# A change to a kernel

A Trainium2 kernel in raw Bass. Each change is traced through the code before it is run; then its result is given, and at the end why.

## The inputs

The reference program's inputs, by name, type and shape:

~~~text
L0_attn_hidden_states: float32 [2, 2048, 256]
L0_attn_Wq: float32 [256, 256]
L0_attn_bq: float32 [256]
L0_attn_Wqa: float32 [256, 16]
L0_attn_bqa: float32 [16]
L0_attn_Wk: float32 [256, 256]
L0_attn_bk: float32 [256]
L0_attn_Wka: float32 [256, 16]
L0_attn_bka: float32 [16]
L0_attn_Wt: float32 [256, 256]
L0_attn_bt: float32 [256]
L0_ffn_norm_weight: float32 [256]
L0_ffn_router_w: float32 [8, 256]
L0_ffn_sw1: float32 [256, 1024]
L0_ffn_sb1: float32 [1024]
L0_ffn_sw2: float32 [1024, 256]
L0_ffn_sb2: float32 [256]
L0_ffn_ew1: float32 [8, 256, 1024]
L0_ffn_eb1: float32 [8, 1024]
L0_ffn_ew2: float32 [8, 1024, 256]
L0_ffn_eb2: float32 [8, 256]
~~~

## The kernel

This version passes the check below. Parts that the changes do not touch are left out, as marked.

~~~python
from contextlib import ExitStack
import numpy as np
import concourse.bass as bass
from concourse import mybir
ALU = mybir.AluOpType
ACT = mybir.ActivationFunctionType
F32 = mybir.dt.float32
F32R = mybir.dt.float32r
BF16 = mybir.dt.bfloat16
I32 = mybir.dt.int32
U32 = mybir.dt.uint32
X = mybir.AxisListType.X
P = 128
D, KD = 256, 2
H, MH = 1024, 8
E = 8
NH = 16
B, S = 2, 2048
T = B * S
NT = T // P
CH = 4
NC = NT // CH
GRP = [(0, 8), (8, 16), (16, 24), (24, 32)]
ZGRP = [(0, 8), (8, 16), (16, 24), (24, 32)]
ROWS = {"S": 4, "A": 4, "B": 2, "C": 1}
PATTERN = "BACABBACABACABBACABACACABAC"
NA, NBT, NCT = (PATTERN.count(k) for k in "ABC")
SLOTS = NA + NBT + NCT
UNITS = 4 * NA + 2 * NBT + NCT
ROW_B, ROW_C, ROW_END = 4 * NA * P, (4 * NA + 2 * NBT) * P, UNITS * P
SH = NT // 4
SA = 5
SZ = SH - SA
FIND = 2
CW = 72
NP = 2 * NT
PAIRS = 8
MAXU = T // P
W2 = KD * H
EPS_LN, EPS_RMS, EPS_W = 1e-5, 1e-8, 1e-6
SCALE = float(D // NH) ** -0.5
C_ID, C_TRI, C_ONE = 0, P, 2 * P
C_EYE = 3 * P
C_HM = C_EYE + KD * D
C_IOTA = C_HM + KD * NH
C_SCAN = C_IOTA + NT * E
C_THR = C_SCAN + E * NT
C_RHO = C_THR + E * MAXU
C_CUM = C_RHO + SLOTS * E
C_LANE = C_CUM + 3 * E
C_TILE = C_LANE + P
C_ROW = C_TILE + NP
C_HILO = C_ROW + 1
C_ALL = C_HILO + 1
A_WQT = 0
A_WQA = KD * D
A_WKA = A_WQA + KD * 32
A_BQ = A_WKA + KD * 32
A_BK = A_BQ + KD
A_RW = A_BK + KD
A_BQA = A_RW + KD * 32
A_BKA = A_BQA + 1
A_WQ = A_BKA + 1
A_WK, A_WT, A_WKT = A_WQ + KD * D, A_WQ + 2 * KD * D, A_WQ + 3 * KD * D
A_ALL = A_WKT + KD * D
def build(nc, x, consts, attn, norm, bt, wpack, b1pack, b2pack, out):
    with ExitStack() as ctx:
        def sb(name, shape, dt=F32):
            return ctx.enter_context(nc.sbuf_tensor(name, shape, dt))
        def ps(name, shape):
            return ctx.enter_context(nc.psum_tensor(name, shape, F32))
        def sem(name):
            return ctx.enter_context(nc.semaphore(name))
        zs = nc.dram_tensor("token_in", [T, D], F32).ap()
        ys = nc.dram_tensor("token_out", [2 * T, D], F32).ap()
        x_sb = sb("x_sb", [P, NT, D])
        with ExitStack() as experts:
            w3 = experts.enter_context(nc.sbuf_tensor("w3", [P, 2, W2], F32R))
        with ExitStack() as projection:
            xlow = projection.enter_context(nc.sbuf_tensor("xlow", [P, SH, KD, 512], F32R))
# ... lines 81 to 88 left out
        mrow = sb("mrow", [1, B, 32])
        top = sb("top", [P, 8, NT])
        posm = sb("posm", [P, E, NT])
        sel = posm[:].rearrange("p e t -> p (e t)")[:, 0:P]
# ... lines 93 to 105 left out
        pos = sb("pos", [P, 2, NT], U32)
        dst = sb("dst", [P, CW], U32)
        src = sb("src", [P, CW], U32)
        raw = sb("raw", [P, 2, W2])
        with ExitStack() as routing:
            routing.enter_context(nc.sbuf_tensor("two_slots", [P, 2, 2, W2], F32))
            unit_hot = [routing.enter_context(nc.sbuf_tensor(f"unit_hot{i}", [P, PAIRS, CW], BF16)) for i in range(2)]
            value_hot = [routing.enter_context(nc.sbuf_tensor(f"value_hot{i}", [P, PAIRS, 2, CW], BF16)) for i in range(2)]
            ones_hot = routing.enter_context(nc.sbuf_tensor("ones_hot", [P, NT * E], BF16))
            tri_hot = routing.enter_context(nc.sbuf_tensor("tri_hot", [P, 2, P], BF16))
# ... lines 116 to 122 left out
        with ExitStack() as routing:
            lane_hot = routing.enter_context(nc.sbuf_tensor("lane_hot", [P, 2, PAIRS, P], BF16))
        xin = sb("xin", [P, 2, 4, D])
        with ExitStack() as projection:
            projection.enter_context(nc.sbuf_tensor("mixes", [P, B, KD, D], F32))
            mhl = projection.enter_context(nc.sbuf_tensor("mhl", [P, 2, KD, D], F32R))
# ... lines 129 to 132 left out
        route = flat.rearrange("p (r n) -> p r n", r=8)
        pr, pr2, ra, oh1, oh2, oh = (route[:, i, :].rearrange("p (t e) -> p t e", e=E) for i in range(6))
        tot, inc = (route[:, i, :].rearrange("p (e t) -> p e t", e=E) for i in (6, 7))
        thr = route[:, 2, :].rearrange("p (e m) -> p e m", e=E)
# ... lines 137 to 142 left out
        with ExitStack() as early:
            z_sb = early.enter_context(nc.sbuf_tensor("z_sb", [P, NT, D], F32))
            att = early.enter_context(nc.sbuf_tensor("att", [P, A_ALL], F32))
            cpair = early.enter_context(nc.sbuf_tensor("cpair", [P, B, D], F32R))
            one2 = early.enter_context(nc.sbuf_tensor("one2", [P, P], F32R))
            stats = early.enter_context(nc.sbuf_tensor("stats", [P, NT, 6], F32))
            ssum, sdif, sm2, mean, var, vare, rstd, nmr = (
                early.enter_context(nc.sbuf_tensor(name, [P, NT], F32))
                for name in ("ssum", "sdif", "sm2", "mean", "var", "vare", "rstd", "nmr"))
            gk = early.enter_context(nc.sbuf_tensor("gk", [P, KD, B, 32], F32))
            pool_sb = early.enter_context(nc.sbuf_tensor("pool_sb", [P, B, KD, NH], F32))
# ... lines 154 to 157 left out
        RING = 4
# ... lines 159 to 188 left out
        def tiles_of(rows, a, z):
            b = a * B // NT
            return rows[b][:, a - b * NT // B:z - b * NT // B, :]
# ... lines 192 to 195 left out
        C_POOL, C_HEAD = 0, D
        C_FOLD, C_SB, C_SUM, C_MAX = 0, 2 * P, 2 * P, 3 * P
        def wide(ap, n):
            return ap.rearrange("p (o n) -> p o n", o=1).to_broadcast([ap.shape[0], P // n, n])
# ... lines 200 to 217 left out
        dve_step, pool_step = sem("dve_step"), sem("pool_step")
# ... lines 219 to 222 left out
        def by_batch(name):
            return [sem(f"{name}{b}") for b in range(B)]
# ... lines 225 to 246 left out
        NG = len(kinds)
# ... lines 248 to 250 left out
        L0 = [sum(2 * r for r in nrow[:g]) for g in range(NG + 1)]
        lows_before = [L0[g] + max(0, j - 2 if kinds[g] == "C" else j) for g in range(NG) for j in range(steps[g])]
        Q0 = [sum(nrow[:g]) for g in range(NG + 1)]
        use = [min(max(g - SA + 1, 0), SLOTS + 1) for g in range(NG)]
        nth = [kinds[:g].count(kinds[g]) for g in range(NG)]
        late_w1 = [g > 0 and kinds[g - 1] + kinds[g] == "CA" for g in range(NG)]
# ... lines 257 to 261 left out
        QX = Q0[SA + SLOTS] - Q0[SA]
# ... lines 263 to 267 left out
        def _(sp):
            def load_x(c):
                sp.dma_start(x_sb[:, c * CH:(c + 1) * CH, :],
                             tiles_of(x_rows, c * CH, (c + 1) * CH)).then_inc(x_loaded[c], 16)
# ... lines 272 to 286 left out
            def matrix(u, h, e):
                if u >= 1:
                    sp.wait_ge(w_lo[h], u)
                src = wpack[e] if isinstance(e, int) else wpack[bass.ds(e, 1)].rearrange("a p n -> (a p) n")
                sp.dma_start(raw[:, h, :], src[:, h * W2:(h + 1) * W2]).then_inc(raw_loaded[h], 16)
            def up_bias(u, e):
                one = b1pack[e] if isinstance(e, int) else b1pack[bass.ds(e, 1)].rearrange("a p n -> (a p) n")
                sp.dma_start(b1[:, u % 2, :], one).then_inc(b1_loaded[u % 2], 16)
            def down_bias(u, e):
                two = b2pack[e:e + 1, :] if isinstance(e, int) else b2pack[bass.ds(e, 1), :]
                sp.dma_start(b2[:, u % 2, :], two.to_broadcast([P, D])).then_inc(b2_loaded[u % 2], 16)
# ... lines 298 to 307 left out
            def store_rows(n):
                t = 2 * n
                sp.wait_ge(combined, 2 * n + 2)
                if t >= 4 * SA:
                    sp.wait_ge(out_done, Q0[SA + SLOTS] + t - 4 * SA + 2)
                sp.dma_start(tiles_of(out_rows, t, t + 2), x_sb[:, t:t + 2, :]).then_inc(out_stored, 16)
            def expert_id(j):
                return sp.value_load(eid[0:1, slot_of[j]:slot_of[j] + 1], min_val=0, max_val=E - 1)
# ... lines 316 to 348 left out
        def _(pool):
# ... lines 350 to 357 left out
            def gather(j, q):
                y = unit_of[j] + q
                if j >= 2:
                    pool.wait_ge(blkT_ps, j - 1)
                nc.gpsimd.indirect_dma_start(
                    xin[:, j % 2, q, :], None, zs, bass.IndirectOffsetOnAxis(src[:, y:y + 1], 0)
                ).then_inc(xin_loaded[j % 2], 16)
            def scatter(j, q):
                n = Q0[SA + j] - Q0[SA] + q
                y = unit_of[j] + q
                pool.wait_ge(out_done, Q0[SA + j] + q + 1)
                nc.gpsimd.indirect_dma_start(
                    ys, bass.IndirectOffsetOnAxis(dst[:, y:y + 1], 0), yo[:, n % 4, :], None,
                    bounds_check=2 * T - 1, oob_is_err=False
                ).then_inc(y_stored[n % 4], 16)
# ... lines 373 to 387 left out
            def busy(bank, n):
                for _ in range(n):
                    mm(bank, ident, cst[:, 0:256], start=True, stop=True)
# ... lines 391 to 437 left out
            def turn_max(b, r):
                pe.wait_ge(rowmax_ready[b], r + 1)
                nc.tensor.transpose(psD[0:1, b, 0:P], small[:, b, 1:2], ident).then_inc(rowmaxT_ps[b], 1)
            def spread_max(b, r):
                pe.wait_ge(headmax_ready[b], r + 1)
                for g in range(4):
                    last = mm(psD[32 * g:32 * g + 32, b, C_MAX:C_MAX + P], mrow[0:1, b, :], ones[0:1, 0:P],
                              start=True, stop=True)
                last.then_inc(max_ps[b], 1)
            def turn_probs(b, r):
                pe.wait_ge(prob_ready[b], r + 1)
                for j in range(4):
                    last = nc.tensor.transpose(psU[:, 2 + b, j * P:(j + 1) * P], prob[:, b, j * P:(j + 1) * P], ident)
                last.then_inc(probT_ps[b], 1)
            def pool_rows(b, r):
                pe.wait_ge(probT_ready[b], r + 1)
                for j in range(4):
                    for g in range(4):
                        mm(psD[32 * g:32 * g + 32, b, C_POOL:C_POOL + D], eT[:, b, j, g, :],
                           z_sb[:, b * (S // P) + 4 * g + j, :], start=(j == 0), stop=(j == 3))
                mm(psD[:, b, C_SUM:C_SUM + P], sel, small[:, b, 5:6].to_broadcast([P, P]), start=True, stop=True).then_inc(pooled_ps[b], 1)
            def turn_pooled(b, r):
                pe.wait_ge(pooled_div[b], r + 1)
                for k in range(KD):
                    last = nc.tensor.transpose(psD[:, b, C_POOL + k * P:C_POOL + (k + 1) * P],
                                               pooled[:, b, k * P:(k + 1) * P], ident)
                last.then_inc(pooledT_ps[b], 1)
            def project_pooled(b, r):
                pe.wait_ge(pooled_sb[b], r + 1)
                pe.wait_ge(att_loaded, 16)
                wmat = (wq, wk)[r]
                for n in range(KD):
                    for k in range(KD):
                        last = mm(psD[:, b, C_HEAD + n * P:C_HEAD + (n + 1) * P], wmat[:, k, n * P:(n + 1) * P],
                                  wide(pool_sb[:, b, k, :], NH), start=(k == 0), stop=(k == KD - 1))
                last.then_inc(headed_ps[b], 1)
# ... lines 474 to 521 left out
            def router(b):
                pe.wait_ge(zT_ready, (b + 1) * NT // 4)
                pe.wait_ge(rw_ready, 1)
                for k in range(KD):
                    for g in range(4):
                        n = 4 * b + g
                        last = mm(psD[32 * g:32 * g + 32, b, :], rwT[:, k, :], xT[:, n, k, :],
                                  start=(k == 0), stop=(k == KD - 1))
                last.then_inc(logits_ps, 1)
            def ranks():
                pe.wait_ge(onehot_ready, 1)
                mm(psT[:, 1, 0:NT * E], tri_hot[:, 0, :], ones_hot[:], start=True, stop=True)
                mm(psT[:, 1, NT * E:2 * NT * E], tri_hot[:, 1, :], ones_hot[:], start=True, stop=True).then_inc(rank_ps, 1)
            def turn(j):
                pe.wait_ge(xin_loaded[j % 2], 16 * rows_of_side[j])
                if j == 0:
                    pe.wait_ge(idx_ready, 1)
                for q in range(nrow[SA + j]):
                    for k in range(KD):
                        last = nc.tensor.transpose(psT[:, k, q * P:(q + 1) * P], xin[:, j % 2, q, k * P:(k + 1) * P], ident)
                last.then_inc(blkT_ps, 1)
            def find(i):
                pe.wait_ge(lane_hot_ready, i + 1)
                pe.wait_ge(value_hot_ready, i + 1)
                for n in range(PAIRS):
                    last = mm(psT[:, 0, 0:2 * CW], lane_hot[:, i % 2, n, :],
                              value_hot[i % 2][:, n].rearrange("p s c -> p (s c)"),
                              start=(i == 0 and n == 0), stop=(i == NP // PAIRS - 1 and n == PAIRS - 1))
                last.then_inc(found_ps, 1)
# ... lines 551 to 565 left out
            def turn_hidden(g):
                for j in range(2):
                    n = G0[g] + 2 + j
                    pe.wait_ge(hid_ready, n - 1)
                    for i in range(4):
                        last = nc.tensor.transpose(psU[:, n % 4, i * P:(i + 1) * P], hid[:, (n - 2) % 4, i * P:(i + 1) * P], ident)
                    last.then_inc(up_ps, 1)
# ... lines 573 to 610 left out
                    def rest(c):
                        if q == 0 and c * rows % 512 == 0:
                            pe.wait_ge(hlo_ready, L0[g] + c * rows // 512 + 1)
                        part = slice(c * rows + q * P, c * rows + (q + 1) * P)
                        return mm(acc[:, 1, :], hlo[:, part], whi[slot][:, c * D:(c + 1) * D], start=False, stop=(c == MH - 1))
# ... lines 616 to 752 left out
        def _(act):
            copy = ACT.Copy
            def rows_out(q):
                act.wait_ge(xnT_ps, q + 1)
                nc.scalar.activation(xT[:, q // 2, :, q % 2 * 256:(q % 2 + 1) * 256],
                                     psT[:, q % 2, :].rearrange("p (k n) -> p k n", k=KD),
                                     copy).then_inc(xnT_ready, 1)
            def normalise_odd(i):
                act.wait_ge(nmr_ready, i + 1)
                for t in [t for t in by_act if GRP[i][0] <= t < GRP[i][1]]:
                    nc.scalar.activation(z_sb[:, t, :], x_sb[:, t, :], ACT.Identity, bias=nmr[:, t:t + 1],
                                         scale=rstd[:, t:t + 1]).then_inc(xn_odd, 1)
            def z_rows(a, z):
                act.wait_ge(nmr2_ready, a // 8 + 1)
                for t in range(a, z):
                    nc.scalar.activation(z_sb[:, t, :], x_sb[:, t, :], ACT.Identity, bias=nmr[:, t:t + 1],
                                         scale=zscale[:, t:t + 1]).then_inc(z_odd if t % 2 else z_even, 1)
            def split_hi(h, u, slot):
                act.wait_ge(raw_loaded[h], 16 * (u + 1))
                for half in (slice(0, W2 // 2), slice(W2 // 2, W2)):
                    nc.scalar.activation(whi[slot][:, half], raw[:, h, half], copy).then_inc(w_hi[h], 1)
            def exponentials(b, r):
                act.wait_ge(bias_ready[b], r + 1)
                nc.scalar.activation(prob[:, b, :], psU[:, b, :], ACT.Exp, bias=small[:, b, 4:5], scale=SCALE,
                                     accum_out=small[:, b, 5:6]).then_inc(prob_ready[b], 1)
            def probs_out(b, r):
                act.wait_ge(probT_ps[b], r + 1)
                nc.scalar.activation(eT[:, b].rearrange("p i g h -> p (i g h)"), psU[:, 2 + b, :],
                                     copy).then_inc(probT_ready[b], 1)
            def pooled_out(b, r):
                act.wait_ge(rsum_ready[b], r + 1)
                nc.scalar.activation(pooled[:, b, :], psD[:, b, C_POOL:C_POOL + D], copy,
                                     scale=small[:, b, 6:7]).then_inc(pooled_div[b], 1)
            def mix_out(b):
                act.wait_ge(m_ps[b], 1)
                nc.scalar.activation(mhl[:, 0].rearrange("p k n -> p (k n)"), psU[:, b, :], copy).then_inc(m_ready[b], 1)
            def rows_high(n):
                act.wait_ge(xnT_ready, 2 * (n + 1))
                nc.scalar.activation(xhigh[n // 4][:, n % 4].rearrange("p k n -> p (k n)"),
                                     xT[:, n].rearrange("p k n -> p (k n)"), copy).then_inc(xhigh_ready, 1)
            def z_out(q):
                act.wait_ge(zT_ps, q + 1)
                for k in range(KD):
                    last = nc.scalar.activation(xT[:, q // 2, k, q % 2 * 256:(q % 2 + 1) * 256], psT[:, q % 2, k * 256:(k + 1) * 256],
                                                copy, scale=nw[:, k:k + 1])
                last.then_inc(zT_ready, 1)
            def logits_out(r):
                act.wait_ge(logits_ps, r + 1)
                nc.scalar.activation(lgT[:, r, :], psD[:, r, :], copy).then_inc(logits_sb, 1)
# ... lines 802 to 815 left out
            def rows_outs(first, end):
                for q in range(first, end):
                    rows_out(q)
            def z_outs(first, end):
                for q in range(first, end):
                    z_out(q)
# ... lines 822 to 883 left out
            def hidden(g):
                act.wait_ge(b1_loaded[use[g] % 2], 16 * (use[g] // 2 + 1))
                for j in range(steps[g]):
                    evict(g, j)
# ... lines 888 to 900 left out
            def row_values(i):
                act.wait_ge(unit_hot_ready, i + 1)
                nc.scalar.activation(value_hot[i % 2][:, :, 0, :], unit_hot[i % 2][:], copy,
                                     scale=cst[:, C_ROW:C_ROW + 1]).then_inc(value_hot_ready, 1)
            for r in range(2):
                act.wait_ge(lgT_ps, r + 1)
                nc.scalar.activation(
                    pr[:, r * 16:(r + 1) * 16, :].rearrange("p (g i) e -> p i g e", g=4),
                    psT[:, r, :].rearrange("p (i g e) -> p i g e", i=4, g=4)[:, :, :, 0:E],
                    ACT.Exp, scale=-1.0).then_inc(el_ready, 1)
# ... lines 911 to 948 left out
        def _(dve):
            count = [0]
            def link(ins):
                count[0] += 1
                ins.then_inc(dve_step, 1)
                dve.wait_ge(dve_step, count[0])
            V = nc.vector
# ... lines 956 to 970 left out
            def stats_of(c):
                if c >= 2:
                    dve.wait_ge(x_loaded[c], 16)
                for t in range(c * CH, (c + 1) * CH):
                    if c < 2:
                        dve.wait_ge(first_loaded[t // 2], 16)
                    last = V.bn_stats(stats[:, t, :], x_sb[:, t, :])
                return last
            def first_moments(i):
                a, z = GRP[i]
                link(stats_of(z // CH - 1))
                moments(a, z, False, var_ready)
            def offsets(i):
                a, z = GRP[i]
                dve.wait_ge(rstd_ready, i + 1)
                V.scalar_tensor_tensor(nmr[:, a:z], mean[:, a:z], -1.0, rstd[:, a:z],
                                       ALU.mult, ALU.mult).then_inc(nmr_ready, 1)
            def normalise_even(a, z):
                for t in [t for t in by_dve if a <= t < z]:
                    V.tensor_scalar(z_sb[:, t, :], x_sb[:, t, :], mean[:, t:t + 1], rstd[:, t:t + 1],
                                    ALU.subtract, ALU.mult).then_inc(xn_even, 1)
            def folded_query():
                dve.wait_ge(fold_ps, 1)
                V.tensor_copy(aq[:], psD[:, 0, C_FOLD:C_FOLD + KD * P].rearrange("p (k h) -> p k h", k=KD)[:, :, 0:32])
                for b in range(B):
                    last = V.tensor_tensor(small[:, b, 0:1], psD[:, 0, C_SB:C_SB + 1], att[:, A_BQA:A_BQA + 1], ALU.add)
                last.then_inc(aq_ready, 1)
            def helpers():
                link(V.tensor_reduce(own, ident.rearrange("p (g h) -> p h g", g=4), X, ALU.add))
                V.tensor_copy(sel.rearrange("p (g h) -> p g h", g=4),
                              own.rearrange("p (o h) -> p o h", o=1).to_broadcast([P, 4, 32]))
                for n in range(KD):
                    V.tensor_scalar(bqrep[:, n, :], ones[:, 0:32], att[:, A_BQ + n:A_BQ + n + 1], None, ALU.mult)
                V.tensor_copy(one2[:], ones)
            def row_max(b, r):
                dve.wait_ge(score_ps[b], r + 1)
                V.tensor_reduce(small[:, b, 1:2], psU[:, b, :], X, ALU.max).then_inc(rowmax_ready[b], 1)
            def head_max(b, r):
                dve.wait_ge(rowmaxT_ps[b], r + 1)
                V.tensor_reduce(mrow[0:1, b, :], psD[0:1, b, 0:P].rearrange("p (g h) -> p h g", g=4), X,
                                ALU.max).then_inc(headmax_ready[b], 1)
            def softmax_bias(b, r):
                dve.wait_ge(max_ps[b], r + 1)
                if r == 0:
                    dve.wait_ge(aq_ready, 1)
                else:
                    dve.wait_ge(key_ready[b], 1)
                link(V.tensor_tensor(small[:, b, 2:3], psD[:, b, C_MAX:C_MAX + 1], small[:, b, 0:1], ALU.add))
                link(V.tensor_tensor(small[:, b, 3:4], small[:, b, 0:1], small[:, b, 2:3], ALU.subtract))
                V.tensor_scalar(small[:, b, 4:5], small[:, b, 3:4], SCALE, None, ALU.mult).then_inc(bias_ready[b], 1)
            def first_lo(h, n):
                half = slice(n * W2 // 2, (n + 1) * W2 // 2)
                dve.wait_ge(w_hi[h], n + 1)
                last = V.tensor_tensor(wlo[h][:, half], raw[:, h, half], whi[h][:, half].bitcast(F32), ALU.subtract)
                if n:
                    last.then_inc(w_lo[h], 1)
            def reciprocal_sum(b, r):
                dve.wait_ge(pooled_ps[b], r + 1)
                V.reciprocal(small[:, b, 6:7], psD[:, b, C_SUM:C_SUM + 1]).then_inc(rsum_ready[b], 1)
            def add_groups(b, r):
                dve.wait_ge(pooledT_ps[b], r + 1)
                V.tensor_reduce(pool_sb[:, b], psD[:, b, C_POOL:C_POOL + D]
                                .rearrange("p (k g h) -> p k h g", k=KD, g=4)[:, :, 0:NH, :], X,
                                ALU.add).then_inc(pooled_sb[b], 1)
            def own_head(b, r):
                dve.wait_ge(headed_ps[b], r + 1)
                link(V.tensor_tensor(dtmp[:, b], psD[:, b, C_HEAD:C_HEAD + KD * P].rearrange("p (n h) -> p n h", n=KD)[:, :, 0:NH],
                                     hm, ALU.mult))
                link(V.tensor_reduce(dred[:, b, :], dtmp[:, b], X, ALU.add))
            def pooled_query(b):
                own_head(b, 0)
                link(V.tensor_tensor(pq[:, b, :], dred[:, b, :], att[:, A_BQ:A_BQ + KD], ALU.add))
                for n in range(KD):
                    last = V.tensor_scalar(gk[:, n, b, :], wka[:, n, :], pq[:, b, n:n + 1], None, ALU.mult)
                last.then_inc(gk_ready[b], 1)
            def folded_key(b):
                dve.wait_ge(key_ps[b], 1)
                V.tensor_copy(bk_[:, b], psD[:, b, C_FOLD:C_FOLD + KD * P].rearrange("p (k h) -> p k h", k=KD)[:, :, 0:32])
                V.tensor_tensor(small[:, b, 0:1], psD[:, b, C_SB:C_SB + 1], att[:, A_BKA:A_BKA + 1],
                                ALU.add).then_inc(key_ready[b], 1)
# ... lines 1051 to 1059 left out
            def bias_row(b):
                dve.wait_ge(crow_ps[b], 1)
                link(V.tensor_tensor(crow, psD[0:2, b, 0:D], bt_bc[0:2, :], ALU.add))
                link(V.tensor_copy(chi.bitcast(F32R), crow))
                V.scalar_tensor_tensor(cpair[0:2, b, :], chi, cst[0:2, C_HILO:C_HILO + 1], crow,
                                       ALU.mult, ALU.add).then_inc(crow_ready[b], 1)
            def mix_low(b):
                dve.wait_ge(m_ready[b], 1)
                V.tensor_tensor(mhl[:, 1].rearrange("p k n -> p (k n)"), psU[:, b, :],
                                mhl[:, 0].rearrange("p k n -> p (k n)").bitcast(F32), ALU.subtract).then_inc(m_low[b], 1)
            def rows_low(n):
                dve.wait_ge(score_ps[n // 4], 2)
                dve.wait_ge(xhigh_ready, n + 1)
                V.tensor_tensor(xlow[:, n].rearrange("p k n -> p (k n)"), xT[:, n].rearrange("p k n -> p (k n)"),
                                xhigh[n // 4][:, n % 4].rearrange("p k n -> p (k n)").bitcast(F32),
                                ALU.subtract).then_inc(xlow_ready, 1)
            def add_rows(q):
                dve.wait_ge(proj_ps, q + 1)
                pair = x_sb[:, 2 * q:2 * q + 2, :]
                V.tensor_tensor(pair, psU[:, 2 * ((q + 1) % 2) if q < NT // 4 else q % 4, :]
                                .rearrange("p (t n) -> p t n", t=2), pair, ALU.add).then_inc(x1_ready, 1)
                dve.wait_ge(x1_ready, q + 1)
                V.bn_stats(stats[:, 2 * q, :], x_sb[:, 2 * q, :])
                link(V.bn_stats(stats[:, 2 * q + 1, :], x_sb[:, 2 * q + 1, :]))
            def second_moments_of(i):
                a, z = ZGRP[i]
                moments(a, z, True, var2_ready)
            def z_offsets(i):
                dve.wait_ge(zscale_ready, i + 1)
                a, z = ZGRP[i]
                V.scalar_tensor_tensor(nmr[:, a:z], mean[:, a:z], -1.0, zscale[:, a:z],
                                       ALU.mult, ALU.mult).then_inc(nmr2_ready, 1)
            def last_z_rows():
                i = len(ZGRP) - 1
                dve.wait_ge(z_even, ZGRP[i][0] // 2)
                dve.wait_ge(z_odd, ZGRP[i][0] // 2)
                dve.wait_ge(zscale_ready, i + 1)
                for t in range(*ZGRP[i]):
                    V.tensor_scalar(z_sb[:, t, :], x_sb[:, t, :], mean[:, t:t + 1], zscale[:, t:t + 1],
                                    ALU.subtract, ALU.mult).then_inc(z_odd if t % 2 else z_even, 1)
            def turned_lo(g):
                dve.wait_ge(xhi_ready, g + 1)
                rows = nrow[g] * P
                for k in range(KD):
                    if kinds[g] == "S":
                        last = V.tensor_tensor(xhl[:, k, 1, :], xT[:, nth[g], k, :], xhl[:, k, 0, :].bitcast(F32), ALU.subtract)
                    else:
                        last = V.scalar_tensor_tensor(xhl[:, k, 1, 0:rows], psT[:, k, 0:rows], nw[:, k:k + 1],
                                                      xhl[:, k, 0, 0:rows].bitcast(F32), ALU.mult, ALU.subtract)
                last.then_inc(xlo_ready, 1)
            V.memset(flat[:, 0:256], 1.0).then_inc(fill_ready, 1)
            dve.wait_ge(fill_ready, 1)
            for b in range(B):
                V.tensor_scalar(cpair[:, b, :], flat[:, 0:D], 0.0, None, ALU.mult)
            stats_of(0)
            first_moments(0)
            stats_of(2)
            offsets(0)
            normalise_even(0, 8)
            first_moments(1)
            stats_of(4)
            offsets(1)
            normalise_even(8, 16)
            folded_query()
            first_moments(2)
            helpers()
            row_max(0, 0)
            offsets(2)
            normalise_even(16, 20)
            head_max(0, 0)
            normalise_even(20, 24)
            softmax_bias(0, 0)
            stats_of(6)
            first_moments(3)
            reciprocal_sum(0, 0)
            offsets(3)
            normalise_even(24, 28)
            add_groups(0, 0)
            normalise_even(28, 32)
            dve.wait_ge(table_loaded, 16)
            pooled_query(0)
            folded_key(0)
            row_max(0, 1)
            head_max(0, 1)
            softmax_bias(0, 1)
            rows_low(0)
            row_max(1, 0)
            head_max(1, 0)
            rows_low(1)
            reciprocal_sum(0, 1)
            softmax_bias(1, 0)
            add_groups(0, 1)
            rows_low(2)
            pooled_key(0)
            reciprocal_sum(1, 0)
            rows_low(3)
            mix_low(0)
            dve.wait_ge(bt_loaded, 16)
            bias_row(0)
            add_groups(1, 0)
            add_rows(0)
            pooled_query(1)
            add_rows(1)
            folded_key(1)
            add_rows(2)
            row_max(1, 1)
            add_rows(3)
            head_max(1, 1)
            second_moments_of(0)
            softmax_bias(1, 1)
            add_rows(4)
            z_offsets(0)
            rows_low(4)
            add_rows(5)
            add_rows(6)
            reciprocal_sum(1, 1)
            V.tensor_copy(rwT.rearrange("p k n -> p (k n)"), rw_in).then_inc(rw_ready, 1)
            rows_low(5)
            add_groups(1, 1)
            rows_low(6)
            pooled_key(1)
            rows_low(7)
            add_rows(7)
            second_moments_of(1)
            mix_low(1)
            bias_row(1)
            z_offsets(1)
            add_rows(8)
            first_lo(0, 0)
            add_rows(9)
            first_lo(0, 1)
            add_rows(10)
            add_rows(11)
            second_moments_of(2)
            add_rows(12)
            add_rows(13)
            z_offsets(2)
            turned_lo(0)
            add_rows(14)
            add_rows(15)
            second_moments_of(3)
            last_z_rows()
            def low(g, j):
                n = G0[g] + (j + 2 if kinds[g] == "C" else j)
                part = slice(j * 512, (j + 1) * 512)
                dve.wait_ge(hid_ready, n + 1)
                if high_by_dve[L0[g] + j]:
                    V.tensor_copy(hhi[:, part], hid[:, n % 4, :]).then_inc(hhi_ready, 1)
                    dve.wait_ge(hhi_ready, casts[L0[g] + j])
                    if kinds[g] == "C":
                        dve.wait_ge(down_done, Q0[g])
                V.tensor_tensor(hlo[:, part], hid[:, n % 4, :], hhi[:, part].bitcast(F32),
                                ALU.subtract).then_inc(hlo_ready, 1)
            def lows(g, first, end):
                for j in range(first, end):
                    low(g, j)
            def hidden(g):
                if late_w1[g]:
                    low(g, 0)
                    whole_half(use[g] + 1, 0)
                    lows(g, 1, 3)
                    whole_half(use[g] + 1, 1)
                    lows(g, 3, 8)
                else:
                    lows(g, 0, 2 * nrow[g])
            def whole_half(u, n):
                half = slice(n * W2 // 2, (n + 1) * W2 // 2)
                slot = 2 * u % 4
                dve.wait_ge(raw_loaded[0], 16 * (u + 1))
                V.tensor_copy(whi[slot][:, half], raw[:, 0, half]).then_inc(w_hi[0], 1)
                half_lo(0, u, n)
            def out_rows_of(g, q):
                n, u = Q0[g] + q, use[g]
                acc = psD[:, n % 2, :].rearrange("p (s n) -> p s n", s=2)
                if kinds[g] == "S":
                    row = x_sb[:, 4 * nth[g] + q, :]
                    if g > SA:
                        dve.wait_ge(bias_added, NT)
                    dve.wait_ge(down_done, n + 1)
                    V.tensor_tensor(row, acc[:, 0, :], row, ALU.add).then_inc(half_added, 1)
                else:
                    y = n - Q0[SA]
                    row = yo[:, y % 4, :]
                    dve.wait_ge(b2_loaded[u % 2], 16 * (u // 2 + 1))
                    dve.wait_ge(down_done, n + 1)
                    if y >= 4:
                        dve.wait_ge(y_stored[y % 4], 16 * (y // 4))
                    V.tensor_tensor(row, acc[:, 0, :], b2[:, u % 2, :], ALU.add).then_inc(half_added, 1)
                dve.wait_ge(half_added, n + 1)
                V.tensor_tensor(row, acc[:, 1, :], row, ALU.add).then_inc(out_done, 1)
            def half_lo(h, u, n):
                half = slice(n * W2 // 2, (n + 1) * W2 // 2)
                slot = (2 * u + h) % 4
                dve.wait_ge(w_hi[h], 2 * u + n + 1)
                last = V.tensor_tensor(wlo[slot][:, half], raw[:, h, half], whi[slot][:, half].bitcast(F32), ALU.subtract)
                if n:
                    last.then_inc(w_lo[h], 1)
            def finish(g):
                u = use[g] + 1
                fresh = g + 1 < NG and use[g + 1] == u
                ahead = fresh and u + 1 <= SLOTS + 1 and not late_w1[g + 1]
                if g + 1 < NG:
                    turned_lo(g + 1)
                if nrow[g] == 4:
                    if g == SA - 1:
                        half_lo(0, u, 0)
                        half_lo(0, u, 1)
                    out_rows_of(g, 0)
                    if fresh:
                        half_lo(1, u, 0)
                    out_rows_of(g, 1)
                    if fresh:
                        half_lo(1, u, 1)
                    out_rows_of(g, 2)
                    if ahead:
                        half_lo(0, u + 1, 0)
                        half_lo(0, u + 1, 1)
                    if kinds[g + 1] != "C":
                        out_rows_of(g, 3)
                    if kinds[g] == "A" and kinds[g + 1] != "C":
                        shared_bias(nth[g])
                else:
                    if kinds[g] == "C":
                        out_rows_of(g - 1, 3)
                    half_lo(1, u, 0)
                    half_lo(1, u, 1)
                    for q in range(nrow[g]):
                        out_rows_of(g, q)
                    if kinds[g] == "C":
                        shared_bias(nth[g - 1])
                    if ahead:
                        half_lo(0, u + 1, 0)
                        half_lo(0, u + 1, 1)
            def shared_bias(i):
                if i == 0:
                    dve.wait_ge(bias_loaded, 16)
                    dve.wait_ge(out_done, 4 * SA)
                for t in range(3 * i, min(NT, 3 * i + 3)):
                    V.tensor_tensor(x_sb[:, t, :], x_sb[:, t, :], b2s[:], ALU.add).then_inc(bias_added, 1)
            def over_e(ap):
                return ap.rearrange("p (t o) -> p t o", o=1).to_broadcast([P, NT, E])
            def line(tensor):
                return tensor[:].rearrange("p t e -> p (t e)")
            def best(src, row, onehot):
                link(V.tensor_reduce(top[:, row, :], src[:], X, ALU.max))
                link(V.tensor_tensor(ra[:], src[:], over_e(top[:, row, :]), ALU.is_equal))
                link(V.scalar_tensor_tensor(line(ra), line(ra), -float(E), iota.rearrange("p t e -> p (t e)"),
                                            ALU.mult, ALU.add))
                link(V.tensor_reduce(top[:, row + 1, :], ra[:], X, ALU.min))
                link(V.tensor_scalar(top[:, row + 1, :], top[:, row + 1, :], float(E), None, ALU.add))
                link(V.tensor_tensor(onehot[:], iota, over_e(top[:, row + 1, :]), ALU.is_equal))
            low(0, 0)
            first_lo(1, 0)
            lows(0, 1, 3)
            first_lo(1, 1)
            low(0, 3)
            dve.wait_ge(el_ready, 2)
            link(V.tensor_scalar(line(pr), line(pr), 1.0, None, ALU.add))
            link(V.reciprocal(line(pr), line(pr)))
            best(pr, 0, oh1)
            lows(0, 4, 8)
            out_rows_of(0, 0)
            link(V.scalar_tensor_tensor(line(pr2), line(oh1), -2.0, line(pr), ALU.mult, ALU.add))
            best(pr2, 2, oh2)
            V.tensor_copy(tri_hot[:].rearrange("p s n -> p (s n)"), cst[:, C_TRI:C_TRI + 2 * P])
            V.tensor_tensor(ones_hot[:], line(oh1), line(oh2), ALU.add).then_inc(onehot_ready, 1)
            out_rows_of(0, 1)
            link(V.tensor_tensor(top[:, 4, :], top[:, 0, :], top[:, 2, :], ALU.add))
            link(V.tensor_scalar(top[:, 4, :], top[:, 4, :], EPS_W, None, ALU.add))
            link(V.reciprocal(top[:, 5, :], top[:, 4, :]))
            V.tensor_tensor(top[:, 6, :], top[:, 0, :], top[:, 5, :], ALU.mult)
            link(V.tensor_tensor(top[:, 7, :], top[:, 2, :], top[:, 5, :], ALU.mult))
            turned_lo(1)
            def per_e(ap, n):
                return ap.rearrange("p (e o) -> p e o", o=1).to_broadcast([P, E, n])
            def counts():
                dve.wait_ge(rank_read, 1)
                link(V.tensor_tensor_scan(inc[:].rearrange("p e t -> p (e t)"), cst[:, C_SCAN:C_SCAN + E * NT],
                                          tot[:].rearrange("p e t -> p (e t)"), 0.0, ALU.mult, ALU.add))
                link(V.tensor_tensor(tot[:], inc[:], tot[:], ALU.subtract))
                V.tensor_tensor(posm[:], posm[:], tot[:], ALU.add)
                link(V.tensor_tensor(thr[:], inc[:, :, NT - 1:NT].to_broadcast([P, E, MAXU]),
                                     cst[:, C_THR:C_THR + E * MAXU].rearrange("p (e m) -> p e m", e=E), ALU.is_gt))
                V.tensor_reduce(cnt[:, 0, :], thr.rearrange("p e (m r) -> p e m r", r=4)[:, :, :, 3], X, ALU.add)
                V.tensor_reduce(half_u[:], thr.rearrange("p e (m r) -> p e m r", r=2)[:, :, :, 1], X, ALU.add)
                link(V.tensor_reduce(whole_u[:], thr, X, ALU.add))
                V.scalar_tensor_tensor(cnt[:, 1, :], cnt[:, 0, :], -2.0, half_u[:], ALU.mult, ALU.add)
                link(V.scalar_tensor_tensor(cnt[:, 2, :], half_u[:], -2.0, whole_u[:], ALU.mult, ALU.add))
                link(V.tensor_tensor_scan(cum[:].rearrange("p c e -> p (c e)"), cst[:, C_CUM:C_CUM + 3 * E],
                                          cnt[:].rearrange("p c e -> p (c e)"), 0.0, ALU.mult, ALU.add))
            def places():
                link(V.tensor_scalar(ends[:, 0, :], cum[:, 0, :], 4.0 * P, None, ALU.mult))
                link(V.tensor_scalar(base[:, 0:1], ends[:, 0, E - 1:E], float(ROW_B), None, ALU.max))
                link(V.tensor_scalar(ends[:, 1, :], cum[:, 1, :], 2.0 * P, base[:, 0:1], ALU.mult, ALU.add))
                link(V.tensor_scalar(base[:, 1:2], ends[:, 1, E - 1:E], float(ROW_C), None, ALU.max))
                link(V.tensor_scalar(ends[:, 2, :], cum[:, 2, :], float(P), base[:, 1:2], ALU.mult, ALU.add))
                V.tensor_scalar(base[:, 2:3], ends[:, 1, E - 1:E], float(ROW_C - 2 * P), float(ROW_B - 2 * P - ROW_C),
                                ALU.is_gt, ALU.mult)
                V.scalar_tensor_tensor(offs[:, 0, :], cnt[:, 0, :], -4.0 * P, ends[:, 0, :], ALU.mult, ALU.add)
                V.scalar_tensor_tensor(offs[:, 1, :], cnt[:, 1, :], -2.0 * P, ends[:, 1, :], ALU.mult, ALU.add)
                link(V.scalar_tensor_tensor(offs[:, 2, :], cnt[:, 2, :], -float(P), ends[:, 2, :], ALU.mult, ALU.add))
                V.tensor_scalar(over[:], offs[:, 2, :], float(ROW_END), None, ALU.is_ge)
                link(V.tensor_scalar(base[:, 3:4], base[:, 2:3], float(ROW_C - 2 * P - ROW_END), None, ALU.add))
                link(V.scalar_tensor_tensor(offs[:, 2, :], over[:], base[:, 3:4], offs[:, 2, :], ALU.mult, ALU.add))
                link(V.tensor_scalar(edge[:, 0, :], cnt[:, 0, :], 4.0 * P, None, ALU.mult))
                link(V.scalar_tensor_tensor(edge[:, 1, :], cnt[:, 1, :], 2.0 * P, edge[:, 0, :], ALU.mult, ALU.add))
                V.tensor_tensor(lift[:, 0, :], offs[:, 1, :], edge[:, 0, :], ALU.subtract)
                link(V.tensor_tensor(lift[:, 1, :], offs[:, 2, :], edge[:, 1, :], ALU.subtract))
                link(V.tensor_tensor(lift[:, 1, :], lift[:, 1, :], lift[:, 0, :], ALU.subtract))
                link(V.tensor_tensor(lift[:, 0, :], lift[:, 0, :], offs[:, 0, :], ALU.subtract))
            def whole_positions():
                V.tensor_tensor(tot[:], posm[:], per_e(edge[:, 0, :], NT), ALU.is_ge)
                link(V.tensor_tensor(inc[:], posm[:], per_e(edge[:, 1, :], NT), ALU.is_ge))
                V.tensor_tensor(tot[:], tot[:], per_e(lift[:, 0, :], NT), ALU.mult)
                V.tensor_tensor(inc[:], inc[:], per_e(lift[:, 1, :], NT), ALU.mult)
                link(V.tensor_tensor(posm[:], posm[:], per_e(offs[:, 0, :], NT), ALU.add))
                link(V.tensor_tensor(tot[:], tot[:], inc[:], ALU.add))
                link(V.tensor_tensor(posm[:], posm[:], tot[:], ALU.add))
            def own_positions():
                for k, (onehot, prod) in enumerate(((oh1, ra), (oh2, pr2))):
                    link(V.tensor_tensor(prod[:], onehot[:], posm[:].rearrange("p e t -> p t e"), ALU.mult))
                    link(V.tensor_reduce(top[:, 4 + k, :], prod[:], X, ALU.add))
                    V.tensor_copy(pos[:, k, :], top[:, 4 + k, :])
            def experts_of_slots():
                rho = cst[:, C_RHO:C_RHO + SLOTS * E].rearrange("p (n e) -> p n e", e=E)
                first = 0
                for row, skip in ((0, 0), (1, NA), (2, NA + NBT)):
                    n = SLOTS - skip
                    last = V.tensor_tensor(bcmp[:, first:first + n, :], rho[:, skip:, :],
                                           ends[:, row:row + 1, :].to_broadcast([P, n, E]), ALU.is_ge)
                    first += n
                link(last)
                nB, nC = NBT + NCT, NCT
                four, two, one = slots[:, 0:SLOTS], slots[:, SLOTS:SLOTS + nB], slots[:, SLOTS + nB:SLOTS + nB + nC]
                more, most = slots[:, SLOTS + nB + nC:SLOTS + 2 * nB + nC], slots[:, SLOTS + 2 * nB + nC:SLOTS + 2 * nB + 2 * nC]
                link(V.tensor_reduce(slots[:, 0:first], bcmp, X, ALU.add))
                V.tensor_scalar(more, two, -float(E), None, ALU.add)
                link(V.tensor_scalar(most, one, -float(E), None, ALU.add))
                V.scalar_tensor_tensor(more, four[:, NA:], float(E), more, ALU.is_ge, ALU.mult)
                link(V.scalar_tensor_tensor(most, two[:, NBT:], float(E), most, ALU.is_ge, ALU.mult))
                link(V.tensor_tensor(four[:, NA:], four[:, NA:], more, ALU.add))
                link(V.tensor_tensor(four[:, NA + NBT:], four[:, NA + NBT:], most, ALU.add))
                link(V.tensor_scalar(four, four, float(E - 1), None, ALU.min))
                V.tensor_copy(eid[:], four).then_inc(routed, 1)
            def lane_and_unit():
                whole = pos[:].rearrange("p k t -> p (k t)")
                units, rest = part[:, 0, :], part[:, 1, :]
                V.tensor_scalar(units, whole, 7, None, ALU.logical_shift_right)
                link(V.tensor_scalar(rest, whole, P - 1, None, ALU.bitwise_and))
                V.tensor_copy(place[:, 0, :], units)
                link(V.tensor_copy(place[:, 1, :], rest))
            def hot(i):
                pair = slice(i * PAIRS, (i + 1) * PAIRS)
                unit, lane = (place[:, s, pair].rearrange("p (n o) -> p n o", o=1) for s in range(2))
                if i >= 2:
                    dve.wait_ge(found_ps, i - 1)
                V.tensor_tensor(unit_hot[i % 2][:], lanes[:, :, 0:CW].to_broadcast([P, PAIRS, CW]),
                                unit.to_broadcast([P, PAIRS, CW]), ALU.is_equal).then_inc(unit_hot_ready, 1)
                V.tensor_tensor(lane_hot[:, i % 2], lanes.to_broadcast([P, PAIRS, P]),
                                lane.to_broadcast([P, PAIRS, P]), ALU.is_equal)
                dve.wait_ge(unit_hot_ready, i + 1)
                V.tensor_tensor(value_hot[i % 2][:, :, 1, :], unit_hot[i % 2][:],
                                tiles[:, pair].to_broadcast([P, PAIRS, CW]), ALU.mult).then_inc(lane_hot_ready, 1)
            def rows_of_slots():
                dve.wait_ge(found_ps, NP // PAIRS)
                row, tile = psT[:, 0, 0:CW], psT[:, 0, CW:2 * CW]
                V.tensor_copy(found[:, 0, :], row)
                link(V.tensor_scalar(found[:, 1, :], row, 0.0, float(2 * T + 1), ALU.is_equal, ALU.mult))
                link(V.scalar_tensor_tensor(found[:, 2, :], tile, float(P), found[:, 0, :], ALU.mult, ALU.add))
                V.scalar_tensor_tensor(dst[:], found[:, 2, :], -1.0, found[:, 1, :], ALU.add, ALU.add).then_inc(idx_ready, 1)
                dve.wait_ge(idx_ready, 1)
                V.tensor_scalar(src[:], dst[:], T - 1, None, ALU.bitwise_and).then_inc(idx_ready, 1)
            counts()
            out_rows_of(0, 2)
            out_rows_of(0, 3)
            low(1, 0)
            places()
            lows(1, 1, 4)
            experts_of_slots()
            lows(1, 4, 8)
            whole_positions()
            out_rows_of(1, 0)
            own_positions()
            out_rows_of(1, 1)
            lane_and_unit()
            turned_lo(2)
            out_rows_of(1, 2)
            hot(0)
            out_rows_of(1, 3)
            hot(1)
            hidden(2)
            for q in range(4):
                hot(2 + q)
                out_rows_of(2, q)
                if q == 0:
                    turned_lo(3)
            lows(3, 0, 4)
            hot(6)
            lows(3, 4, 8)
            out_rows_of(3, 0)
            hot(7)
            out_rows_of(3, 1)
            turned_lo(4)
            out_rows_of(3, 2)
            out_rows_of(3, 3)
            rows_of_slots()
            for g in range(4, SA + SLOTS):
                hidden(g)
                finish(g)
            def combine(n, summed):
                t = min(2 * n + 2, summed)
                r = n % RING
                dve.wait_ge(token_rows[r], 32 * (n // RING + 1))
                dve.wait_ge(out_done, Q0[SA + SLOTS] + t - 4 * SA if t > max(2 * n, 4 * SA) else 4 * SA)
                for k in range(2):
                    for i in range(2):
                        t = 2 * n + i
                        if k:
                            dve.wait_ge(combined_half, t + 1)
                        V.scalar_tensor_tensor(x_sb[:, t, :], ring[r][:, k, i, :], top[:, 6 + k, t:t + 1], x_sb[:, t, :],
                                               ALU.mult, ALU.add).then_inc(combined if k else combined_half, 1)
            done = 0
            for g in range(SA + SLOTS, NG):
                for first, last in ((0, 2), (2, 4), (4, 6), (6, 8)):
                    lows(g, first, last)
                    if first < 2 * min(3, g - SA - SLOTS + 1 + (g == SA + SLOTS + 1)) and g > SA + SLOTS and done < 13:
                        combine(done, 4 * nth[g])
                        done += 1
                if g + 1 < NG:
                    turned_lo(g + 1)
                for q in range(4):
                    if 2 * done > 4 * nth[g] + q:
                        dve.wait_ge(combined, 4 * nth[g] + q + 1)
                    out_rows_of(g, q)
                    if done < NT // 2:
                        combine(done, 4 * nth[g] + q + 1)
                        done += 1
def constants():
    c = np.zeros((P, C_ALL), np.float32)
    p = np.arange(P)
    c[:, C_ID:C_ID + P] = np.eye(P)
    c[:, C_TRI:C_TRI + P] = p[:, None] < p[None, :]
    c[:, C_ONE:C_ONE + P] = 1
    c[:, C_EYE:C_EYE + KD * D] = np.eye(D).reshape(KD, P, D).transpose(1, 0, 2).reshape(P, KD * D)
    feature = np.arange(KD)[None, :, None] * P + p[:, None, None]
    c[:, C_HM:C_HM + KD * NH] = (feature // (D // NH) == np.arange(NH)).reshape(P, KD * NH)
    c[:, C_IOTA:C_IOTA + NT * E] = np.tile(np.arange(E), NT)
    c[:, C_SCAN:C_SCAN + E * NT] = np.tile(np.arange(NT) > 0, E)
    c[:, C_THR:C_THR + E * MAXU] = np.tile(np.arange(MAXU) * P, E)
    first = np.concatenate([np.arange(NA) * 4 * P, ROW_B + np.arange(NBT) * 2 * P, ROW_C + np.arange(NCT) * P])
    c[:, C_RHO:C_RHO + SLOTS * E] = np.repeat(first, E)
    c[:, C_CUM:C_CUM + 3 * E] = np.tile(np.arange(E) > 0, 3)
    c[:, C_LANE:C_LANE + P] = np.arange(P)
    c[:, C_TILE:C_TILE + NP] = np.arange(NP)
    c[:, C_ROW] = p + 1
    c[1, C_HILO] = -1
    return c
def rows_first(m):
    return np.ascontiguousarray(m.reshape(KD, P, -1).transpose(1, 0, 2).reshape(P, -1))
def kernel(**inputs):
    import concourse.bacc as bacc
    from concourse.bass_utils import run_bass_kernel_spmd
    a = {k: np.asarray(v) for k, v in inputs.items()}
    A, F = "L0_attn_", "L0_ffn_"
    heads = lambda m: np.concatenate([m, np.zeros((D, 32 - NH), np.float32)], 1)
    head_bias = lambda v: np.concatenate([v, np.zeros(32 - NH, np.float32)] * 4)[:, None]
    attn = np.concatenate([
        rows_first(a[A + "Wq"].T), rows_first(heads(a[A + "Wqa"])), rows_first(heads(a[A + "Wka"])),
        rows_first(a[A + "bq"]), rows_first(a[A + "bk"]),
        rows_first(np.concatenate([a[F + "router_w"].T, np.zeros((D, 32 - E), np.float32)], 1)), head_bias(a[A + "bqa"]), head_bias(a[A + "bka"]),
        rows_first(a[A + "Wq"]), rows_first(a[A + "Wk"]), rows_first(a[A + "Wt"]), rows_first(a[A + "Wk"].T)], 1)
    w1 = np.concatenate([a[F + "ew1"], a[F + "sw1"][None]])
    w2 = np.concatenate([a[F + "ew2"], a[F + "sw2"][None]])
    w1 = w1.reshape(E + 1, KD, P, H).transpose(0, 2, 1, 3).reshape(E + 1, P, W2)
    w2 = w2.reshape(E + 1, MH, P, D).transpose(0, 2, 1, 3).reshape(E + 1, P, W2)
    arrays = {
        "x": a[A + "hidden_states"],
        "consts": constants(),
        "attn": attn,
        "norm": rows_first(a[F + "norm_weight"]),
        "bt": a[A + "bt"][None],
        "wpack": np.concatenate([w1, w2], 2),
        "b1pack": np.concatenate([a[F + "eb1"], a[F + "sb1"][None]]).reshape(E + 1, MH, P).transpose(0, 2, 1),
        "b2pack": np.concatenate([a[F + "eb2"], a[F + "sb2"][None]]),
    }
    nc = bacc.Bacc("TRN2", target_bir_lowering=False, num_devices=1)
    feeds, args = {}, []
    for name, v in arrays.items():
        v = np.ascontiguousarray(v)
        feeds["in_" + name] = v
        args.append(nc.dram_tensor("in_" + name, v.shape, mybir.dt.from_np(v.dtype), kind="ExternalInput").ap())
    out = nc.dram_tensor("out", (B, S, D), F32, kind="ExternalOutput").ap()
    build(nc, *args, out)
    return run_bass_kernel_spmd(nc, [feeds], core_ids=[0]).results[0]["out"]
~~~

## The check

Each version is built for the chip and then run in the instruction-level simulator with its race detector on. The run must end, and the outputs must be finite and agree with the reference within bounds. A version can fail by a data race, a semaphore race, a deadlock, NaN or inf, wrong values, a read of memory that it has not written, or a refusal by the build. The simulator fills memory that was never written with NaN and refuses most reads of bytes that still belong to an earlier tile.

## Change 1, to the kernel above

~~~diff
--- before.py
+++ after.py
@@ -1301,7 +1301,7 @@
             def line(tensor):
                 return tensor[:].rearrange("p t e -> p (t e)")
             def best(src, row, onehot):
-                link(V.tensor_reduce(top[:, row, :], src[:], X, ALU.max))
+                link(V.tensor_reduce(top[:, row, :], src[:], X, ALU.min))
                 link(V.tensor_tensor(ra[:], src[:], over_e(top[:, row, :]), ALU.is_equal))
                 link(V.scalar_tensor_tensor(line(ra), line(ra), -float(E), iota.rearrange("p t e -> p (t e)"),
                                             ALU.mult, ALU.add))
@@ -1314,16 +1314,16 @@
             first_lo(1, 1)
             low(0, 3)
             dve.wait_ge(el_ready, 2)
-            link(V.tensor_scalar(line(pr), line(pr), 1.0, None, ALU.add))
-            link(V.reciprocal(line(pr), line(pr)))
+            link(V.tensor_scalar(line(pr), line(pr), 1.0, 1e38, ALU.add, ALU.min))
             best(pr, 0, oh1)
             lows(0, 4, 8)
             out_rows_of(0, 0)
-            link(V.scalar_tensor_tensor(line(pr2), line(oh1), -2.0, line(pr), ALU.mult, ALU.add))
+            link(V.scalar_tensor_tensor(line(pr2), line(oh1), 2e38, line(pr), ALU.mult, ALU.add))
             best(pr2, 2, oh2)
             V.tensor_copy(tri_hot[:].rearrange("p s n -> p (s n)"), cst[:, C_TRI:C_TRI + 2 * P])
             V.tensor_tensor(ones_hot[:], line(oh1), line(oh2), ALU.add).then_inc(onehot_ready, 1)
             out_rows_of(0, 1)
+            link(V.reciprocal(top[:, 0:4:2, :], top[:, 0:4:2, :]))
             link(V.tensor_tensor(top[:, 4, :], top[:, 0, :], top[:, 2, :], ALU.add))
             link(V.tensor_scalar(top[:, 4, :], top[:, 4, :], EPS_W, None, ALU.add))
             link(V.reciprocal(top[:, 5, :], top[:, 4, :]))
@@ -1434,16 +1434,15 @@
             out_rows_of(0, 3)
             low(1, 0)
             places()
-            lows(1, 1, 4)
+            lows(1, 1, 8)
             experts_of_slots()
-            lows(1, 4, 8)
+            out_rows_of(1, 0)
             whole_positions()
-            out_rows_of(1, 0)
+            out_rows_of(1, 1)
             own_positions()
-            out_rows_of(1, 1)
-            lane_and_unit()
             turned_lo(2)
             out_rows_of(1, 2)
+            lane_and_unit()
             hot(0)
             out_rows_of(1, 3)
             hot(1)
~~~

### Trace

1. Hunks in order.
 - `best`: the value reduce into `top[:, row, :]` becomes `ALU.min`.
 - Scores: `pr` becomes min(1+e, 1e38) with no reciprocal; `pr2` becomes `oh1 * 2e38 + pr`; a linked `V.reciprocal(top[:, 0:4:2, :], ...)` is added before `top[:, 4, :]`.
 - DVE order: `lows(1, 4, 8)` now precedes `experts_of_slots()` (which increments `routed`); `out_rows_of(1, 0)` precedes `whole_positions()`, `out_rows_of(1, 1)` precedes `own_positions()`, and `lane_and_unit()` follows `out_rows_of(1, 2)`.

2. Does the minimum select the same experts? ACT writes `pr` as `ACT.Exp, scale=-1.0`, i.e. e = exp(-logit). The old value 1/(1+e) falls as e rises, so its maximum is the minimum of 1+e. With `row = 0`, `ra` is 1 at the minimum; `ra * -E + iota` gives index-8 there and index elsewhere; the existing min plus 8 yields the lowest matching index. The one-hot keeps its meaning.

3. Does the second choice exclude the first? `oh1` is 0 or 1. The chosen entry becomes at most 2e38 + 1e38 = 3e38, below the fp32 maximum of about 3.4e38; others stay at most 1e38. No inf arises, and 0 * 2e38 is 0. An exponential above 1e38 that is still finite is clamped by `ALU.min` at 1e38. The second minimum is thus another expert. Near-equal sigmoids that rounded together before may separate now, a choice at almost equal weights.

4. Are the weights restored? Rows 0 and 2 hold 1+e of the two winners. `top[:, 0:4:2, :]` selects rows 0 and 2, shape [128, 2, 32], so index rows 1 and 3 are untouched. The in-place reciprocal gives both sigmoids, and the linked add into row 4 reads them. Rows 6 and 7 follow as before. A clamped winner gives 1e-38, and `EPS_W` keeps row 5 finite. Input and output are fp32 SBUF with identical access patterns, legal on VectorE.

5. Ordering of the added instruction: rows 0 and 2 were written by linked reduces in `best`, whose later instructions were linked too, so its input is complete. Its own `link` waits before the row 4 add. Removing the old reciprocal leaves `link(V.tensor_scalar(line(pr) ...))` between the write of `pr` and `best`. `dve.wait_ge(el_ready, 2)` remains in front.

6. Does a late `routed` close a cycle? `lows(1, 1, 8)` waits for `hid_ready` up to G0[1]+8 before `experts_of_slots`. Group 1 is type S, and `use[1]` = max(1-5+1, 0) = 0, so its weights and biases are the shared ones, not those selected by `eid`. The first slot use is `use[5]` = 1, and DVE needs its high half only in `finish(4)` through `half_lo(0, u, 0)`. The ACT and SP streams between are left out, so the place of `split_hi` for u = 1 is not visible; the printed consumers do not require it within group 1.

7. Other wait orders: `lows(1,...)`, then rows 0 and 1, `turned_lo(2)`, row 2, `hot(0)`, row 3, `hot(1)` keep their mutual order. PE and ACT therefore see `hlo_ready`, `out_done`, `xlo_ready` and `unit_hot_ready` in the old sequence.

8. Is `pos` safe? The last `V.tensor_copy(pos[:, k, :], ...)` is unlinked. Before `lane_and_unit`, `out_rows_of(1, 2)` issues a later DVE add and executes `dve.wait_ge(half_added, n + 1)`, n = 6. VectorE is a strict FIFO queue in the Trainium skill, and this waits for a later instruction's completion, so the copy is behind it.

9. Is `place` safe now that `hot(0)` follows at once? The copy to `place[:, 0, :]` is unlinked, the next to `place[:, 1, :]` linked. That wait covers the later copy, and the earlier lies before it in the FIFO; the Trainium skill's stale-read case has no semaphore between, unlike here.

10. `whole_positions` reads `edge`, `lift`, `offs` and `posm`, all behind linked instructions of `places` and `counts`. `own_positions` reads `posm` after its linked add. It reuses `ra` (sharing bytes with `thr`) and `pr2`; the `thr` reads in `counts` precede linked scans, and row 0 needs `pr` no more.

11. Weighing: the arithmetic is an equivalent restatement, and the moved blocks keep their producers behind waits. The riskiest change is `routed` after all of `lows(1, 1, 8)`; `use[1]` = 0 supports its progress, with the unseen ACT and SP placement as remaining doubt. The riskiest new access, the strided reciprocal, closes on the links in `best` and its own `link`. The forecast is a pass.

Verdict before the run: it passes the check (chance of passing: 86 in 100).

### Result

The version passed the check. It also gave the right result on a Trainium2 chip.

## Why change 1 passed

A near version failed with a data race:

~~~text
RaceCondition: Single-core race (core 0)
READ(pos) without proper synchronization with prior op WRITE(pos) which is DVE instruction #374, but this READ is only synchronized with DVE instructions through #373.
Prior Instruction I-8791 : DVE TensorCopy wait:S[dve_step]>=124 out=[dt.uint32@pos_set+32:[[64, 128], [1, 32]]] in=[dt.float32@top_set+160:[[256, 128], [1, 32]]] 
[cut]
~~~

From that version to this one:

~~~diff
--- before.py
+++ after.py
@@ -1442,6 +1442,6 @@
             own_positions()
             turned_lo(2)
+            out_rows_of(1, 2)
             lane_and_unit()
-            out_rows_of(1, 2)
             hot(0)
             out_rows_of(1, 3)
~~~

The easiest place to break was the read of `pos` in `lane_and_unit()`. The last `V.tensor_copy(pos[:, k, :], top[:, 4 + k, :])` (k = 1) has no `link`. In this version `out_rows_of(1, 2)` comes between: with n = 4 + 2 = 6, its first add increments `half_added`, and `dve.wait_ge(half_added, n + 1)` waits for 7. That add is issued after the copy on a queue that is strict FIFO, so the wait covers the copy. In the kernel before the change, `out_rows_of(1, 1)` (n = 5) did the same.

The near version calls `lane_and_unit()` straight after `turned_lo(2)`. That function waits on `xhi_ready` and only increments `xlo_ready`, so no wait covers the copy. The message names exactly this: READ(pos) against the copy to `pos_set+32`, DVE #374, synchronized only through #373.

The deciding rule, that a same-engine read-after-write on VectorE needs a covering wait or an explicit drain, comes from the message and the Trainium skill. The skill also reports that one intervening DVE op removed the stale read it measured, and `turned_lo(2)` supplies two, so harm to the near version on a chip is unclear (not run).

The score rewrite holds: 1+e reverses the order, 2e38 excludes the first choice, and the linked reciprocal restores both weights.

The trace in hindsight. Step 8 decided it: it saw the unlinked copy to `pos` and named the `half_added` wait at n = 6 as cover, which is the very access the near version lost. Step 11 called the strided reciprocal the riskiest new access; the near run points to step 8's read instead. Steps 6 and 11 left the ACT and SP placement open because those lines are not printed, and step 6's type S for group 1 rests on the unprinted `kinds`. The simulator run ended and the chip gave the right result, so the later `routed` closed no cycle there.

To carry over. When blocks are reordered on VectorE, find each unlinked write and check that a wait on an increment by that write or a later VectorE compute instruction (direct, or through another engine that had waited for it), or an explicit drain, still stands before its first reader; an intervening block that waits only for other engines which had not waited for it does not count for the checker.
